# A change to a kernel

A Trainium2 kernel in raw Bass. Each change is traced through the code before it is run; then its result is given, and at the end why.

## The inputs

The reference program's inputs, by name, type and shape:

~~~text
x: float32 [6250, 256]
src: int32 [100000]
dst: int32 [100000]
L0_gnn_Wl1: float32 [256, 256]
L0_gnn_Wr1: float32 [256, 256]
L0_gnn_att1: float32 [4, 64]
L0_gnn_b1: float32 [256]
L0_gnn_Wl2: float32 [256, 256]
L0_gnn_Wr2: float32 [256, 256]
L0_gnn_att2: float32 [4, 64]
L0_gnn_b2: float32 [256]
L1_gnn_W: float32 [8, 256, 32]
L1_gnn_a: float32 [8, 64]
~~~

## The kernel

This version passes the check below. Parts that the changes do not touch are left out, as marked.

~~~python
from contextlib import ExitStack
import concourse.bass as bass
from concourse import mybir
P = 128
GI = 16
Q = 4
K4 = GI // Q
ATT0 = K4 - 1
D = 256
ROW = D + 8
WIN = 9 * GI - 1
BIG = 1e30
# ... lines 13 to 20 left out
DVE = mybir.EngineType.DVE
PE = mybir.EngineType.PE
# ... lines 23 to 31 left out
def gnn_program(nc, x, src, dst, wl1, wr1, att1, b1, wl2, wr2, att2, b2, w_gat, a_gat, out):
    N = out.shape[0]
    CHUNKS = dst.shape[0]
    TILES = x.shape[0] // P
    ITEMS = CHUNKS + TILES - 1
    NG = ITEMS // GI
    NB, BS = cut(ITEMS)
    CB, CS = cut(CHUNKS)
    assert NG % 2 == 0 and NG >= 4 and N % P and TILES >= 4
    FB = 4
    LAST = N - (TILES - 1) * P
    tab = [nc.dram_tensor(f"table{l}", (TILES * P, ROW), F32, kind="Internal").ap() for l in range(3)]
    hx_dram = nc.dram_tensor("hx_dram", (TILES * P, D), F32, kind="Internal").ap()
    idx_dram = nc.dram_tensor("idx_dram", (NG, P, GI), I32, kind="Internal").ap()
    rel_dram = nc.dram_tensor("rel_dram", (ITEMS, P), BF16, kind="Internal").ap()
    key_dram = nc.dram_tensor("key_dram", (ITEMS * P + 2,), F32, kind="Internal").ap()
    flag_dram = nc.dram_tensor("flag_dram", (ITEMS, 4 * P), F32, kind="Internal").ap()
    with ExitStack() as ctx:
        def sb(name, shape, dt=F32):
            return ctx.enter_context(nc.sbuf_tensor(name, shape, dt))
        def psum(name, shape):
            return ctx.enter_context(nc.psum_tensor(name, shape, F32))
        def sem(name):
            return ctx.enter_context(nc.semaphore(name))
        x3 = sb("x3", [P, TILES, 3, D], BF16)
        s3 = x3[:].rearrange("p t s c -> p (t s c)")[:, 0:TILES * 3 * WIN].rearrange("p (t s c) -> p t s c", t=TILES, s=3)
        scratch_words = 23 * NB * P // 2 + max(ITEMS, P) + 3 * 64
# ... lines 59 to 65 stand in the diff
        iota_row = sb("iota_row", [P, P])
        iota_part = sb("iota_part", [P, 1])
        eps_col = sb("eps_col", [P, 1])
        ones_b = sb("ones_b", [P, 1], BF16)
        ones_row = sb("ones_row", [P, P])
        zeros = sb("zeros", [P, 8])
        idx = sb("idx", [P, 2, GI], I32)
        DT = sb("DT", [P, 2, GI * P], BF16)
        spare = DT[:, 0, :]
        wtmp1, b_rest = spare[:, 0:2 * D].bitcast(F32), spare[:, 4 * D:6 * D].bitcast(F32)
        b_high, b_mid, bias3, ones_bf = (spare[:, o:o + n] for o, n in ((2 * D, D), (3 * D, D), (6 * D, D), (7 * D, P)))
# ... lines 77 to 83 stand in the diff
        peak = sb("peak", [P, P])
        mT = sb("mT", [P, P])
        cT = sb("cT", [P, P])
        me = sb("me", [P, P])
        lin = sb("lin", [P, P])
        dif = sb("dif", [P, P])
        span_row = sb("span_row", [1, 2, 2, 8 * (GI + 1)])
        end_row = sb("end_row", [1, 2, 8 * (GI + 1)])
# ... lines 92 to 94 left out
        fr = sb("fr", [P, 3, 8])
# ... lines 96 to 98 left out
        attpad = sb("attpad", [P, 2, P // Q + ATT0])
        g_at = [0]
        def in_g(*shape):
# ... lines 102 to 104 left out
            a = G[:].rearrange("p b i r -> p (b i r)")[:, g_at[0]:g_at[0] + words]
            g_at[0] += words
            return a if len(shape) == 1 else a.rearrange("p (a c) -> p a c", a=shape[0])
        W = sb("W", [P, 2, 544])
# ... lines 109 to 119 left out
        own = in_g(4, ROW)
# ... lines 121 to 125 left out
        assert g_at[0] <= 2 * GI * ROW
        xls = sb("xls", [P, 2, ROW])
        pool_pad = sb("pool_pad", [P, 8])
        pZ = psum("pZ", [P, 2, 512])
        pS = psum("pS", [P, 4, 512])
        pL = psum("pL", [P, 512])
        pM = psum("pM", [P, 512])
        pX, pR = pS[:, 0:2], pS[:, 2:4]
        pSum = [pS[:, 2, 0:D], pS[:, 3, 0:D], pL[:, 0:D], pM[:, 0:D]]
# ... lines 135 to 150 left out
        KI = max(ITEMS, P)
# ... lines 152 to 155 left out
        cmp = x3[:].rearrange("p t s r -> p (t s r)") if CB * ITEMS <= TILES * 3 * D else sb("cmp", [P, CB * ITEMS], BF16)[:]
        cmp = cmp[0:CS, 0:CB * ITEMS].rearrange("p (j k) -> p j k", j=CB)
# ... lines 158 to 218 left out
        zt_done = sem("zt_done")
        relu_done = sem("relu_done")
        wg_done = sem("wg_done")
        added = sem("added")
        seg_done = sem("seg_done")
# ... lines 224 to 236 left out
        m_ready = sem("m_ready")
# ... lines 238 to 244 left out
        drop_ready = sem("drop_ready")
# ... lines 246 to 255 left out
        def tally():
# ... lines 257 to 259 left out
            def up(signal, n=1):
                c = of(signal)
                if c is None:
                    c = [signal, 0]
                    seen.append(c)
                c[1] += n
                return c[1]
# ... lines 267 to 274 left out
            return up, settle, state
# ... lines 276 to 288 left out
        def weighed(i, b, second, late):
            if i < GI // 2:
                return (b, i + GI // 2) if late else None
            return (1 - b, i - GI // 2) if second else None
# ... lines 293 to 315 left out
        def pair(t):
# ... lines 317 to 320 left out
            return isinstance(v, int)
        def per_h(ap, H):
            return ap[:, 0:GI * H].rearrange("p (h i) -> p i h", h=H)
        def by_turn(ap, H):
            return ap.rearrange("p (a h k) -> p a h k", a=Q, h=8)[:, :, 0:H, :]
        def heads_first(row):
# ... lines 327 to 342 stand in the diff
                sp.dma_start(ki[0:CS, 0, 0:CB], dst[:, P - 1:P].rearrange("(j p) o -> p (j o)", p=CS)).then_inc(pre_ld, 16)
            def weights(l):
                if l > 0:
                    sp.wait_ge(mm_done, l * TILES)
                    sp.wait_ge(xr_ready, l * TILES)
                    sp.wait_ge(self_ready, l * TILES)
# ... lines 349 to 365 left out
            def attention_blocks(l):
                att = (att1, att2)[l]
                with nc.allow_non_contiguous_dma(reason="256 attention weights as columns"):
                    for h in range(4):
                        r, q = h % 2, h // 2
                        sp.dma_start(attpad[r * 64:(r + 1) * 64, q, ATT0 + K4 * h:ATT0 + 1 + K4 * h],
                                     att[h:h + 1, :].rearrange("o c -> c o")).then_inc(att_in, 16)
            def rows(t):
                return bass.ds(t * P, P)
            def node_loads(l, *more):
# ... lines 376 to 408 left out
                else:
                    tiles(sp, (load, 0), (store, 4 + l), *more, apart=APART if l == 0 else 0)
# ... lines 411 to 413 left out
            def group_loads(l):
                H = heads(l)
                def body(gh, b):
                    G1 = gh * 2 + (b + l * NG)
                    k0 = (gh * 2 + b) * GI
# ... lines 419 to 421 left out
                    sp.dma_start(idx[:, b, :], idx_dram[bass.ds(gh * 2 + b, 1)].rearrange("o p i -> p (o i)")).then_inc(idx_in[b], 16)
                    sp.dma_start(DT[:, b, :], rel_dram[bass.ds(k0, GI), :].rearrange("k e -> (k e)").partition_broadcast(P)).then_inc(relb_in[b], 16)
# ... lines 424 to 426 left out
                    if l == 2:
                        for h in range(H):
                            sp.dma_start(flags[h * GI:(h + 1) * GI, b].rearrange("p f e -> p (f e)"),
                                         flag_dram[bass.ds(k0, GI), :]).then_inc(flags_in[b], 16)
                    else:
                        of_group = flag_dram[bass.ds(k0, GI), :].rearrange("(k a) f -> a k f", a=Q)
                        for a in range(Q):
                            for h in range(H):
                                at_h = a * (P // Q) + h * K4
                                sp.dma_start(flags[at_h:at_h + K4, b].rearrange("p f e -> p (f e)"), of_group[a]).then_inc(flags_in[b], 16)
                    with nc.allow_non_contiguous_dma(reason="one flag of each chunk, for each head"):
                        for r, (f, e) in enumerate(((2, P - 1), (3, 0))):
                            of = flag_dram[bass.ds(k0, GI), f * P + e:f * P + e + 1].rearrange("k o -> o k")
                            for h in range(H):
# ... lines 441 to 453 left out
            def indices(t, b, h):
                if static(t) and t == REL_STORED:
                    sp.wait_ge(pre_v, PV_REL)
                    sp.dma_start(rel_dram.rearrange("(b p) e -> p b e", p=BS), relbf).then_inc(pre_rel, 16)
                    flat = key_dram[1:1 + ITEMS * P].rearrange("(b p e) -> p b e", p=BS, e=P)
                    sp.dma_start(flat, key).then_inc(pre_key, 16)
                    sp.dma_start(key_dram[0:1], zeros[0:1, 0:1]).then_inc(pre_key, 16)
                    sp.dma_start(key_dram[1 + ITEMS * P:2 + ITEMS * P], zeros[0:1, 0:1]).then_inc(pre_key, 16)
                if static(t) and t == SHIFTED:
                    sp.wait_ge(pre_key, 48)
                    sp.wait_ge(pre_act, 3)
                    sp.dma_start(prev, key_dram[0:ITEMS * P].rearrange("(b p e) -> p b e", p=BS, e=P)).then_inc(pre_shift, 16)
                    sp.dma_start(nxt, key_dram[2:2 + ITEMS * P].rearrange("(b p e) -> p b e", p=BS, e=P)).then_inc(pre_shift, 16)
# ... lines 467 to 486 left out
        def _(pool):
# ... lines 488 to 496 left out
            for b in range(NB):
                for to, frm in ((g_dst, dst), (g_src, src)):
                    nc.gpsimd.indirect_dma_start(
                        out=to[:, b, :], out_offset=None, in_=frm,
                        in_offset=bass.IndirectOffsetOnAxis(ap=ki[0:BS, 0, b:b + 1], axis=0)).then_inc(pre_gather, 16)
            def carry_wait(word=0):
                nc.gpsimd.tensor_tensor(pool_pad[:, word:word + 1], zeros[:, 0:1], zeros[:, 0:1], ALU.add)
            def node_pool(l):
                def clear(t, b, h):
# ... lines 506 to 509 left out
                    if l == 2:
                        nc.gpsimd.tensor_copy(s3[:, bass.ds(t, 1), :, :].rearrange("p o s c -> p (o s c)"),
                                              zeros[:, 0:1].to_broadcast([P, 3 * WIN])).then_inc(s3_zero, 1)
                    nc.gpsimd.tensor_copy(acc[:, bass.ds(t, 1), :].rearrange("p o r -> p (o r)"),
                                          zeros[:, 0:1].to_broadcast([P, ROW])).then_inc(acc_zero, 1)
                def rest(t, b, h):
# ... lines 516 to 519 left out
                    nc.gpsimd.tensor_tensor(r1[:, b, :], xr[:, b, :], part(t, 0), ALU.subtract).then_inc(rest_done, 1)
                def low(t, b, h):
                    pool.wait_ge(middle_done, t + 1)
                    carry_wait(3)
                    nc.gpsimd.tensor_tensor(part(t, 2), r1[:, b, :], part(t, 1), ALU.subtract).then_inc(split_done, 1)
# ... lines 525 to 548 left out
            def gathers(l):
                nc.gpsimd.sem_inc(slots_free, (2 * GI, 2 * GI - 7, 1)[l])
                def body(gh, b):
                    pool.wait_ge(idx_in[b], 16)
                    take(pool, (idx_in[b], 16))
                    for i in range(GI):
# ... lines 555 to 557 left out
                        nc.gpsimd.indirect_dma_start(
                            out=G[:, b, i, :], out_offset=None, in_=tab[l],
                            in_offset=bass.IndirectOffsetOnAxis(ap=idx[:, b, i:i + 1], axis=0)).then_inc(landed[b][i], 16)
# ... lines 561 to 568 left out
        def _(act):
            act.wait_ge(pre_pe, 2)
            for b in range(NB):
                ins = nc.scalar.activation(t_row[0:1, b * BS:(b + 1) * BS], pX[0:1, b // FB, (b % FB) * BS:(b % FB + 1) * BS], ACT.Copy)
            ins.then_inc(pre_act, 1)
            def indices(t, b, h):
                if static(t) and t == REL_COPIED:
                    act.wait_ge(pre_pe, 3)
                    for k in range(NB):
                        ins = nc.scalar.activation(rel_items[:, k * BS:(k + 1) * BS], turned_block(k), ACT.Copy)
                    ins.then_inc(pre_act, 1)
                if static(t) and t == SRC_COPIED:
                    act.wait_ge(pre_pe, 4)
                    for k in range(NB):
                        ins = nc.scalar.activation(src_items[:, k * BS:(k + 1) * BS], turned_block(k), ACT.Copy)
                    ins.then_inc(pre_act, 1)
                if static(t) and t == LAST_COPIED:
                    act.wait_ge(pre_pe, 5)
                    for k in range(NB):
                        ins = nc.scalar.activation(last_items[:, k * BS:(k + 1) * BS], turned_block(k), ACT.Copy)
                    ins.then_inc(pre_act, 1)
            def node_act(l):
# ... lines 591 to 605 left out
                def root(t, b, h):
                    if b % 2:
                        return
                    n = pair(t)
# ... lines 610 to 612 left out
                def turned(t, b, h):
# ... lines 614 to 617 left out
                    nc.scalar.activation(hT[:, b, :], pZ[:, b, 0:D], ACT.Copy).then_inc(ht_ready, 1)
                def products(t, b, h):
# ... lines 620 to 629 left out
                    if l == 1:
                        nc.scalar.activation(selfs[:, bass.ds(t, 1), :].rearrange("p o h -> p (o h)"), pX[:, b, D:D + 4], ACT.Copy)
                    if l == 2:
                        nc.scalar.activation(s_all[:, bass.ds(t, 1), :].rearrange("p o h -> p (o h)"), pX[:, b, ROW:ROW + 8], ACT.Copy)
                    width = ROW if l == 2 else D + 4
                    nc.scalar.activation(xls[:, b, 0:width], pX[:, b, 0:width], ACT.Copy).then_inc(xls_ready, 1)
                    if l == 0:
                        nc.scalar.activation(xr[:, b, :], pR[:, b, 0:D], ACT.Copy)
                        nc.scalar.activation(part(t, 0), pR[:, b, 0:D], ACT.Copy).then_inc(xr_ready, 1)
                def middle(t, b, h):
                    act.wait_ge(rest_done, t + 1)
                    nc.scalar.activation(part(t, 1), r1[:, b, :], ACT.Copy).then_inc(middle_done, 1)
                def part0(t, b, h):
                    act.wait_ge(mm_done, t + (TILES + 1))
                    nc.scalar.activation(part(t, 0), pR[:, b, 0:D], ACT.Copy).then_inc(p0_ready, 1)
                def part1(t, b, h):
                    act.wait_ge(sub1_done, t + 1)
                    nc.scalar.activation(part(t, 1), pR[:, b, 0:D], ACT.Copy).then_inc(p1_ready, 1)
                def part2(t, b, h):
                    act.wait_ge(sub2_done, t + 1)
                    nc.scalar.activation(part(t, 2), pR[:, b, 0:D], ACT.Copy).then_inc(xr_ready, 1)
                def self_rise(t, b, h):
# ... lines 652 to 654 left out
                    nc.scalar.activation(reluT[:, b, :], pL[:, 0:D], ACT.Relu).then_inc(self_relu, 1)
# ... lines 656 to 671 left out
            def edge_act(l):
                H = heads(l)
                def linear(r):
                    if l == 2:
                        nc.scalar.activation(per_h(lin, 8), G[:, r, :, D:ROW], ACT.Copy).then_inc(lin_ready, 1)
                    else:
                        nc.scalar.activation(by_turn(lin[:], 8), G[:, r, :, D:ROW].rearrange("p (k a) h -> p a h k", a=Q), ACT.Copy).then_inc(lin_ready, 1)
                up, settle, state = tally()
                def body(gh, b, first, second, late):
                    c = 1 - b
                    for i in range(GI):
                        if second and i == 0 and l == 2:
                            before = landed_need(l, gh if b == 1 else gh - 1)
                            before = before if static(before) else act.snap(before)
# ... lines 686 to 710 stand in the diff
                                to = end_row[0:1, r, 0:H * (GI + 1)].rearrange("o (h k) -> o h k", h=H)[:, :, 1 - r:GI + 1 - r]
                                if l == 2:
                                    ins = nc.scalar.activation(to, ends.rearrange("o (h k) -> o h k", h=H), ACT.Copy)
                                else:
# ... lines 715 to 723 stand in the diff
                        linear(b)
                    if b == 0 or not second:
                        settle(act)
                groups(l, act, body, state)
            for l in range(3):
                node_act(l)
# ... lines 730 to 732 left out
        def _(pe):
            pe.wait_ge(pre_v, PV_CMP)
            pe.wait_ge(pre_ones, 1)
            for b in range(NB):
                for j in range(CB):
                    mm = nc.tensor.matmul(pM[0:BS, b:b + 1], cmp[:, j, b * BS:(b + 1) * BS], ones_b[0:CS, 0:1],
                                          start=(j == 0), stop=(j == CB - 1))
            mm.then_inc(pre_pe, 1)
            pe.wait_ge(pre_v, PV_COL)
            def row_turn(bank, colf):
                for b in range(NB):
                    mm = nc.tensor.transpose(bank[0:1, b // FB, (b % FB) * BS:(b % FB + 1) * BS], colf(b), ident[0:BS, 0:BS])
                return mm
            def block_turn(tile):
                for k in range(NB):
                    mm = nc.tensor.transpose(turned_block(k), tile[:, k, :], ident[0:BS, 0:BS])
                return mm
# ... lines 750 to 762 left out
            def node_pe(l):
# ... lines 764 to 779 left out
                def turn_h(t, b, h):
# ... lines 781 to 788 left out
                    for q in range(2):
                        mm = nc.tensor.transpose(pZ[:, two, q * P:(q + 1) * P], hbuf[:, b, q * P:(q + 1) * P], ident[:])
                    mm.then_inc(h_turned, 1)
                def products(t, b, h):
# ... lines 793 to 800 left out
                    for q in range(2):
                        mm = nc.tensor.matmul(pX[:, b, 0:width], hT[:, b, q * P:(q + 1) * P], W[:, q, 0:width],
                                              start=(q == 0), stop=(q == 1))
                    if l < 2:
                        for q in range(2):
                            mm = nc.tensor.matmul(pR[:, b, 0:D], hT[:, b, q * P:(q + 1) * P], W[:, q, D + 4:2 * D + 4],
                                                  start=(q == 0), stop=(q == 1))
                    mm.then_inc(mm_done, 1)
# ... lines 809 to 816 left out
                def self_sum(t, b, h):
# ... lines 818 to 821 left out
                    for q in range(2):
                        half = slice(q * P, (q + 1) * P)
                        for n in range(3):
                            nc.tensor.matmul(pL[:, half], x3[:, bass.ds(t, 1), n, half].rearrange("p o c -> p (o c)"), ident_b,
                                             start=(n == 0), stop=False)
                        mm = nc.tensor.matmul(pL[:, half], xls[:, b, half], ident[:], is_transpose=True, start=False, stop=True)
                    mm.then_inc(self_z, 1)
                def self_score(t, b, h):
# ... lines 830 to 833 left out
                    for q in range(2):
                        mm = nc.tensor.matmul(pM[:, 0:4], reluT[:, b, q * P:(q + 1) * P], att_column(q), start=(q == 0), stop=(q == 1))
                    mm.then_inc(self_scored, 1)
# ... lines 837 to 844 left out
            def edge_pe(l):
                H = heads(l)
# ... lines 847 to 852 left out
                up, settle, state = tally()
                settled = {3: wg_done, 4: added, 5: relu_done, 7: scan_done, 9: carry_ready, 10: dif_ready, 11: dt_ready, 12: fx_ready, 13: lin_ready,
                           14: logits_copied}
                def body(gh, b, first, second, late):
                    k0 = (gh * 2 + b) * GI
                    c = 1 - b
                    here = pe.snap(landed_need(l, gh)) if first and l < 2 else None
                    tk = []
                    def load_tiles():
                        tk.extend(nc.values_load_multi_w_load_instructions(
                            t_row[0:1, bass.ds(k0 + len(tk), 4)], engines=(PE,), min_val=0, max_val=TILES - 1,
                            skip_runtime_bounds_check_because="t_k is a tile number by construction")[1])
                    if first:
                        load_tiles()
# ... lines 867 to 873 stand in the diff
                            for s in range(3):
                                mm = nc.tensor.matmul(pL[:, 0:P], s3[:, bass.ds(tk[i], 1), s, GI - 1 - i:9 * GI - 1 - i].rearrange("p o c -> p (o c)"),
                                                      moving, start=(i == 0 and s == 0), stop=False)
                                if freed and s == 0:
                                    mm.then_inc(slots_free, 1)
                            return
                        for q in range(2):
                            half = slice(q * P, (q + 1) * P)
                            for s in range(3):
                                mm = nc.tensor.matmul(z_slot(i)[:, half], x3[:, bass.ds(tk[i], 1), s, half].rearrange("p o c -> p (o c)"),
                                                      moving, start=(s == 0), stop=False)
                                if freed and q == 0 and s == 0:
                                    mm.then_inc(slots_free, 1)
# ... lines 887 to 932 stand in the diff
                        if at:
                            opening, closing = not late and i < GI // 2 + 4, not second and i >= GI // 2 - 2
                            if i == GI // 2 and not late:
                                pe.wait_ge(wg_done, up(wg_done))
                            if i % 2 == 0 and not opening:
                                pe.wait_ge(added, up(added))
                            if i % 2 and not closing:
                                pe.wait_ge(wg_done, up(wg_done))
                            nc.tensor.matmul(pS[:, i % 4, 0:ROW], Dm[:, i % 8, :], G[:, at[0], at[1], :], start=True, stop=True).then_inc(seg_done, 1)
                        if first and i % 4 == 3 and i + 1 < GI:
# ... lines 943 to 945 left out
                    if not second and b == 1:
# ... lines 947 to 953 left out
        def _(dve):
# ... lines 955 to 969 left out
            for j in range(CB):
                ins = v.tensor_scalar(cmp[:, j, :], kbig[0:CS, 0:ITEMS], kf[0:CS, j:j + 1], None, ALU.is_gt)
# ... lines 972 to 974 left out
            v.tensor_copy(ones_row[:], ident[:, 0:1].to_broadcast([P, P]))
            dve.wait_ge(pre_pe, 1)
            pre(v.tensor_copy(ki[0:BS, 0, 0:NB], pM[0:BS, 0:NB]))
            pre(v.tensor_copy(kf[0:BS, 0:NB], ki[0:BS, 2, 0:NB]))
            pre(v.tensor_tensor(kf[0:BS, 0:NB], kf[0:BS, 0:NB], pM[0:BS, 0:NB], ALU.subtract), PV_COL)
            tcol = cols[0:BS, 0:NB]
            pre(v.tensor_scalar(tcol, kf[0:BS, 0:NB], float(P), None, ALU.mult))
            for a in (F1, B1, mT, dif, carry_in, fr, flags):
                v.memset(a[:], 0.0)
            v.memset(span_row[:], -BIG)
            v.memset(end_row[:], -BIG)
            def indices(t, b, h):
# ... lines 987 to 993 left out
                if t == OWN + 2:
                    pre(v.tensor_tensor(rel, dstf, tcol.unsqueeze(2).to_broadcast([BS, NB, P]), ALU.subtract))
# ... lines 996 to 999 left out
                if t == OWN + 5:
                    pre(v.tensor_tensor(nxt, nxt, key, ALU.mult))
                if t == OWN + 6:
                    pre(v.scalar_tensor_tensor(rel, rel, 1.0, nxt, ALU.add, ALU.mult))
# ... lines 1004 to 1007 left out
                if t == OWN + 9:
                    pre(v.scalar_tensor_tensor(key, dstf, 1.0, nxt, ALU.add, ALU.mult), PV_REL)
# ... lines 1010 to 1012 left out
                if t == FLAGS + 1:
                    pre(v.tensor_scalar(flg[:, :, 0, :], dstf, -1.0, BIG, ALU.add, ALU.mult))
                if t == FLAGS + 2:
                    pre(v.tensor_tensor(dstf, key, nxt, ALU.is_equal))
                if t == FLAGS + 3:
                    pre(v.tensor_scalar(flg[:, :, 1, :], dstf, -1.0, BIG, ALU.add, ALU.mult))
# ... lines 1019 to 1026 left out
            def clear_sums():
# ... lines 1028 to 1030 left out
                pre(v.memset(acc_mem[:, 0:TILES * ROW], 0.0), PV_END)
# ... lines 1032 to 1036 left out
            def column_sums(l, q, s):
                H = heads(l)
                o = D + 8 * s
                wtmp = tmp[:, 0, :] if l == 0 else wtmp1
                wlink(v.tensor_tensor(wtmp, W[:, q, 0:D], attb[:, s, :], ALU.mult))
                wlink(v.tensor_reduce(W[:, q, o:o + H], wtmp.rearrange("p (h c) -> p h c", h=H), AX.X, ALU.add))
                if l < 2:
                    wlink(v.tensor_scalar(W[:, q, o:o + H], W[:, q, o:o + H], SLOPE, None, ALU.mult))
            def bias_rows():
                v.memset(ones_bf, 1.0)
                wlink(v.tensor_copy(b_high, bias[:]))
                wlink(v.tensor_tensor(b_rest, bias[:], b_high, ALU.subtract))
                wlink(v.tensor_copy(b_mid, b_rest))
                wlink(v.tensor_tensor(b_rest, b_rest, b_mid, ALU.subtract))
                wlink(v.tensor_scalar(bias3, b_high, ident[:, 0:1], None, ALU.mult))
                wlink(v.scalar_tensor_tensor(bias3, b_mid, ident[:, 1:2], bias3, ALU.mult, ALU.add))
                wlink(v.scalar_tensor_tensor(bias3, b_rest, ident[:, 2:3], bias3, ALU.mult, ALU.add))
            def first_weights():
# ... lines 1055 to 1057 left out
                v.tensor_scalar(att_pos, attb[:, 0, :], 1.0 - SLOPE, None, ALU.mult).then_inc(w_ready, 1)
            def identities():
                v.tensor_copy(ident_b, ident[:])
                v.tensor_scalar(minus_b, ident[:], -1.0, None, ALU.mult).then_inc(w_ready, 1)
            def scale_attention(l):
                dve.wait_ge(att_in, 64 * (l + 1))
                v.tensor_scalar(attpad[:], attpad[:], 1.0 - SLOPE, None, ALU.mult).then_inc(att_ready, 1)
            def node_dve(l):
                H = heads(l - 1)
                HT = H * TILES
                of_nodes = nd.rearrange("p s n -> p (s n)")
                den1, e0, rd, wn, wx, top = (of_nodes[:, s * HT:(s + 1) * HT].rearrange("p (t h) -> p t h", h=H) if s < 3 or l < 3 else None
# ... lines 1070 to 1074 left out
                def denominators(some, nth):
                    den = acc[:, some, D:D + H]
                    e0_, rd_, wn_, wx_ = (None if a is None else a[:, some, :] for a in (e0, rd, wn, wx))
                    den1_, top_, mine = den1[:, some, :], None if top is None else top[:, some, :], selfs[:, some, :]
                    if l < 3:
                        m = acc[:, some, D + 4:D + 8]
                        dlink(v.tensor_scalar(e0_, den, 0.0, None, ALU.is_equal))
                        dlink(v.scalar_tensor_tensor(wn_, e0_, -BIG, m, ALU.mult, ALU.add))
                        dlink(v.tensor_tensor(top_, wn_, mine, ALU.max))
                        v.tensor_tensor(wx_, mine, top_, ALU.subtract)
                        v.tensor_tensor(wn_, wn_, top_, ALU.subtract).then_inc(merge_in, 1)
# ... lines 1086 to 1104 left out
                def merged_two(t, b, h):
# ... lines 1106 to 1109 left out
                    def by_head(ap):
                        return ap.rearrange("p n (h c) -> p n h c", h=H)
# ... lines 1112 to 1116 left out
                    if l == 3:
                        v.tensor_tensor(by_head(tmp[:, of, :]), by_head(num), spread_heads(rd), ALU.mult).then_inc(acc_read, n)
                    else:
# ... lines 1120 to 1123 left out
                        v.tensor_tensor(by_head(tmp[:, of, :]), by_head(num), spread_heads(wn), ALU.mult).then_inc(node_step, n)
# ... lines 1125 to 1128 left out
                def merged(t, b, h):
# ... lines 1130 to 1135 left out
                    if l == 3:
                        v.tensor_tensor(hv(to), hv(num), of_tile(rd, t), ALU.mult).then_inc(acc_read, 1)
                        return
                    dve.wait_ge(own_in[b], (h + (l - 1) * (HALF[b] if b < 2 else 0) + 1) * 16)
                    v.tensor_tensor(hv(own[:, b, 0:D]), hv(own[:, b, 0:D]), of_tile(wx, t), ALU.mult)
                    v.tensor_tensor(hv(to), hv(num), of_tile(wn, t), ALU.mult).then_inc(node_step, 1)
# ... lines 1142 to 1156 left out
                def finish(t, b, h):
                    if b % 2:
                        return
                    n = pair(t)
# ... lines 1161 to 1166 left out
                    v.scalar_tensor_tensor(to[:, :, 1], small[:, 1, b:b + n, 0], -1.0, to[:, :, 0], ALU.mult, ALU.mult).then_inc(var_ready, n)
# ... lines 1168 to 1174 left out
                def self_add(t, b, h):
                    dve.wait_ge(self_scored, t + 1)
                    dve.wait_ge(xls_ready, t + (TILES + 1))
                    mine = selfs[:, bass.ds(t, 1), :].rearrange("p o h -> p (o h)")
                    v.tensor_tensor(mine, pM[:, 0:4], mine, ALU.add).then_inc(self_ready, 1)
                def self_score(t, b, h):
# ... lines 1181 to 1186 left out
                    v.scalar_tensor_tensor(z, z, 0.0, att_pos, ALU.max, ALU.mult).then_inc(self_step, 1)
# ... lines 1188 to 1190 left out
                    v.tensor_tensor(selfs[:, bass.ds(t, 1), :].rearrange("p o h -> p (o h)"), zsum[:, b, 0:4], xls[:, b, D:D + 4],
                                    ALU.add).then_inc(self_ready, 1)
                def own_rest(t, b, h):
                    if static(t) and t < OWN:
                        if t > 1:
                            dve.wait_ge(split_done, t - 1)
                        v.tensor_tensor(r1[:, b, :], xr[:, b, :], part(t, 0), ALU.subtract).then_inc(rest_done, 1)
                def own_low(t, b, h):
                    if static(t) and t < OWN:
                        dve.wait_ge(middle_done, t + 1)
                        v.tensor_tensor(part(t, 2), r1[:, b, :], part(t, 1), ALU.subtract).then_inc(split_done, 1)
# ... lines 1202 to 1211 left out
                if l == 2:
# ... lines 1213 to 1220 left out
                    slink(v.tensor_tensor(s_all, s_all, rows_of(0), ALU.subtract), 2)
                    slink(v.tensor_copy(rows_of(1), s_all), 3)
                    v.tensor_tensor(rows_of(2), s_all, rows_of(1), ALU.subtract).then_inc(split_done, 1)
            n_den = [0]
            def edge_dve(l):
                H = heads(l)
                RW = H * (GI + 1)
                HG = P
                def by_head(row):
                    return row[0:1, 0:RW].rearrange("o (h k) -> o h k", h=H)
                if l > 0:
                    dve.wait_ge(acc_zero, l * TILES)
                    v.memset(end_row[:], -BIG).then_inc(pre_acc, 1)
# ... lines 1234 to 1239 left out
                if l == 0:
# ... lines 1241 to 1243 left out
                    pre(v.tensor_copy(pS[:, :, IOTA:IOTA + P], iota_row[:].unsqueeze(1).to_broadcast([P, 4, P])))
                up, settle, state = tally()
                def body(gh, b, first, second, late):
                    c = 1 - b
                    k0 = (gh * 2 + b) * GI
                    last_group = static(gh) and gh == NG // 2 - 1 and b == 1
                    tq = {}
                    def load_tiles(n):
                        tq.update(zip(range(n, n + 4), nc.values_load_multi_w_load_instructions(
                            t_row[0:1, bass.ds(k0 + (n - 3 * GI // 2 - 4), 4)], engines=(DVE,), min_val=0, max_val=TILES - 1,
                            skip_runtime_bounds_check_because="t_k is a tile number by construction")[1]))
                    def acc_at(n):
                        return acc[:, bass.ds(tq[n], 1), :].rearrange("p o r -> p (o r)")
                    def link(ins):
                        up(dve_link)
                        ins.then_inc(dve_link, 1)
                    def linked():
                        if up(dve_link, 0):
                            dve.wait_ge(dve_link, up(dve_link, 0))
                    def add(n):
                        dve.wait_ge(seg_done, up(seg_done))
                        linked()
                        link(v.tensor_tensor(acc_at(n), acc_at(n), pS[:, n % 4, 0:ROW], ALU.add))
                    if late:
                        load_tiles(0)
                    for s in range(GI // 2):
                        adds = late if s < 6 else second
                        p = (s + 1) % (GI // 2)
                        at = weighed(2 * p, b if p else c, second, late if p else second)
                        if adds:
                            add(2 * s)
                        if at:
                            rel = rel_items[:, bass.ds(k0 + (2 * s + 2 - 3 * GI // 2), 2)]
                            numbers = pS[:, 2 * s % 4, IOTA:IOTA + P] if adds else iota_row[:]
                            ins = v.tensor_tensor(Dm[:, 2 * p % 8:2 * p % 8 + 2, :], numbers.unsqueeze(1).to_broadcast([P, 2, P]),
                                                  rel.unsqueeze(2).to_broadcast([P, 2, P]), ALU.is_equal)
                            if adds:
                                ins.then_inc(added, 1)
                        if adds:
                            add(2 * s + 1)
                            if s == 3 and not at:
                                linked()
                                v.memset(Fout[:], 0.0).then_inc(added, 1)
                            if s == 5 and not second:
                                linked()
                                v.memset(end_row[:], -BIG).then_inc(edge_done, 1)
                        if at:
                            if p == GI // 4:
                                dve.wait_ge(ex_ready, up(ex_ready))
                            for k in range(2):
                                row = G[:, at[0], at[1] + k, :]
                                gv = row[:, 0:D].rearrange("p (h d) -> p h d", h=H)
                                ins = v.tensor_tensor(gv, gv, row[:, D:D + H].unsqueeze(2).to_broadcast([P, H, D // H]), ALU.mult)
                            ins.then_inc(wg_done, 1)
                        if late and s in (1, 3):
                            load_tiles(2 * s + 2)
                        if second and s == 4:
                            load_tiles(3 * GI // 4)
                        if second and s == 0:
                            dve.wait_ge(logits_ready, up(logits_ready))
                            dve.wait_ge(flags_in[c], up(flags_in[c], 16 * (3 * H if l == 2 else (Q + 2) * H)))
                            if l == 2:
                                link(v.scalar_tensor_tensor(cT[:], cT[:], SLOPE, cT[:], ALU.mult, ALU.max))
                                linked()
# ... lines 1308 to 1310 left out
                        if second and s == 1:
                            dve.wait_ge(rows_ready, up(rows_ready))
                            v.tensor_tensor_scan(Fout[0:1, 0:RW], span_row[0:1, c, 0, 0:RW], end_row[0:1, 0, 0:RW], -BIG, ALU.add, ALU.max)
                            link(v.tensor_tensor_scan(Bout[0:1, 0:RW][:, ::-1], span_row[0:1, c, 1, 0:RW][:, ::-1], end_row[0:1, 1, 0:RW][:, ::-1],
                                                      -BIG, ALU.add, ALU.max))
                            v.tensor_tensor(peak[0:HG, :], F1[0:HG, ::-1], B1[0:HG, :], ALU.max)
                            linked()
                            for r, row in enumerate((by_head(Fout)[:, :, 0:GI], by_head(Bout)[:, :, 1:GI + 1])):
                                if l == 2:
                                    ins = v.tensor_copy(carry_in[32 * r:32 * r + 1, :].rearrange("o (h k) -> o h k", h=H), row)
                                else:
                                    ins = v.tensor_copy(heads_first(carry_in[32 * r:32 * r + 1, :]), in_turns(row))
                            ins.then_inc(carry_ready, 1)
                        if second and s == 2:
                            dve.wait_ge(carry_turned, up(carry_turned))
                            link(v.scalar_tensor_tensor(peak[0:HG, :], flags[0:HG, c, 2, :], pM[0:HG, 256:257], peak[0:HG, :], ALU.add, ALU.max))
                            linked()
                            link(v.scalar_tensor_tensor(mT[0:HG, :], flags[0:HG, c, 3, :], pM[0:HG, 257:258], peak[0:HG, :], ALU.add, ALU.max))
                            linked()
                            v.tensor_tensor(dif[0:HG, :], cT[0:HG, :], mT[0:HG, :], ALU.subtract).then_inc(dif_ready, 1)
                        if second and s == 3:
                            dve.wait_ge(m_ready, up(m_ready))
                            top = me[0:1, :].rearrange("o (h i) -> o h i", h=8)[:, :, 0] if l == 2 else heads_first(me[0:1, :])[:, :, 0, 0]
                            link(v.tensor_tensor(fr[0:1, 0, 0:H], by_head(end_row[:, 0])[:, :, 0], top, ALU.subtract))
                            if l < 2:
                                last = last_items[:, bass.ds(k0 - GI, GI)].rearrange("p (k a) -> p k a", a=Q)
                                v.tensor_tensor(G[:, c, :, D + 4:ROW].rearrange("p (k a) h -> p k a h", a=Q),
                                                me[:].rearrange("p (a h k) -> p k a h", a=Q, h=8)[:, :, :, 0:4],
                                                last.unsqueeze(3).to_broadcast([P, K4, Q, 4]), ALU.mult)
                            linked()
                            v.tensor_scalar(fr[0:1, 1, 0:H], fr[0:1, 0, 0:H], 0.0, None, ALU.min).then_inc(drop_ready, 1)
                            v.tensor_copy(by_head(end_row[:, 0])[:, :, 0], by_head(Fout)[:, :, GI]).then_inc(flags_free, 1)
                        if second and s == 5:
                            dve.wait_ge(resc_ready, up(resc_ready))
                            linked()
                            a = acc_at(3 * GI // 4)
                            ah = a[:, 0:D].rearrange("p (h d) -> p h d", h=H)
                            v.tensor_tensor(ah, ah, resc[:, 0:H].unsqueeze(2).to_broadcast([P, H, D // H]), ALU.mult)
                            link(v.tensor_tensor(a[:, D:D + H], a[:, D:D + H], resc[:, 0:H], ALU.mult))
                        if s == 6 and first and not last_group:
# ... lines 1351 to 1358 left out
                    if b == 0 or not second:
                        linked()
# ... lines 1361 to 1372 left out
REL_TURNED, REL_COPIED, REL_STORED = OWN + 11, OWN + 11, OWN + 12
SRC_TURNED, SRC_COPIED, SHIFTED = OWN + 13, OWN + 13, OWN + 16
FLAGS = OWN + 18
FLAGS_STORED, LAST_TURNED, LAST_COPIED = FLAGS + 11, FLAGS + 10, FLAGS + 10
APART = FLAGS + 12
W_IN = [48, 112, 192]
# ... lines 1379 to 1384 stand in the diff
    from concourse.bass_utils import run_bass_kernel_spmd
    x = np.asarray(inputs["x"])
    src, dst = np.asarray(inputs["src"]), np.asarray(inputs["dst"])
    n, e = x.shape[0], src.shape[0]
    tiles, chunks, _ = sizes(n, e)
    xp = np.zeros((tiles * P, D), x.dtype)
# ... lines 1391 to 1405 left out
~~~

## The check

Each version is built for the chip and then run in the instruction-level simulator with its race detector on. The run must end, and the outputs must be finite and agree with the reference within bounds. A version can fail by a data race, a semaphore race, a deadlock, NaN or inf, wrong values, a read of memory that it has not written, or a refusal by the build. The simulator fills memory that was never written with NaN and refuses most reads of bytes that still belong to an earlier tile. The race detector takes semaphore waits and drains, with what follows from them, as order. Queue order serves between TensorE's matmuls and transposes, except in the row-tile case below; on another engine it does not order a compute instruction's write after an earlier compute instruction's read, whatever the distance. It also counts as data races, when nothing orders them, two engines on one PSUM bank and 32-partition quadrant, reads included; two matmuls from different row tiles of one tiling mode into one bank and quadrant; and two Pool instructions in which different Q7 cores both read or both write the same 16 partitions, the cores being counted from each operand's start partition. A wait on an engine's compute instruction covers its earlier compute instructions. Most reads of SBUF or PSUM bytes last written under another tensor's name are refused, padding included.

## Change 1, to the kernel above

~~~diff
--- before.py
+++ after.py
@@ -59,7 +59,7 @@
         acc_mem = sb("acc_mem", [P, max(TILES * ROW, scratch_words)])
         acc = acc_mem[:, 0:TILES * ROW].rearrange("p (t r) -> p t r", r=ROW)
         G = sb("gathered", [P, 2, GI, ROW])
-        rel_items = sb("rel_items", [P, ITEMS])
+        rel_items = sb("rel_items", [P, ITEMS], BF16)
         last_items = sb("last_items", [P, ITEMS], BF16)
         t_row = sb("t_row", [1, ITEMS], I32)
         ident = sb("ident", [P, P])
@@ -77,7 +77,7 @@
         Dm = sb("Dm", [P, 8, P])
         src_items = Dm[:].rearrange("p n e -> p (n e)")[:, 0:ITEMS].bitcast(I32)
         s_all = Dm[:].rearrange("p n e -> p (n e)")[:, 0:8 * TILES].rearrange("p (t h) -> p t h", h=8)
-        reluT = sb("reluT", [P, 5, D])
+        reluT = sb("reluT", [P, 3 * 2, D])
         flags = sb("flags", [P, 2, 4, P])
         F1 = sb("F1", [P, P])
         B1 = sb("B1", [P, P])
@@ -327,16 +327,23 @@
             return row.rearrange("o (a h k) -> o h k a", a=Q, h=8)[:, 0:4]
         def in_turns(ap):
             return ap.rearrange("o h (k a) -> o h k a", a=Q)
+        def relu_pair(i):
+            pair = 1 if i % Q > 1 else i // Q % 2 * 2
+            return reluT[:, 2 * pair:2 * pair + 2, :].rearrange("p i c -> p (i c)")
         def relu_slot(i):
-            return reluT[:, 4 if i % (2 * Q) == Q else i % Q, :]
+            return relu_pair(i)[:, i % 2 * D:(i % 2 + 1) * D]
         def part(t, n):
             return x3[:, bass.ds(t, 1), n, :].rearrange("p o c -> p (o c)")
         def att_column(q):
             return attpad[:, q, ATT0:ATT0 + 4 * K4].rearrange("p (h k) -> p h k", k=K4)[:, :, 0]
         def turned_block(k):
             return (pL, pM)[k // FB][:, k % FB * BS:(k % FB + 1) * BS]
+        def z_pair(i):
+            return pZ[:, i // 2 % 2, 0:2 * D]
         def z_slot(i):
-            return pZ[:, i % 2, 0:D]
+            return z_pair(i)[:, i % 2 * D:(i % 2 + 1) * D]
+        def after(l):
+            return LOGITS if l < 2 else 0
         @block.sync
         def _(sp):
             with nc.allow_non_contiguous_dma(reason="one column of dst, once"):
@@ -686,25 +693,25 @@
                             for n in range(GI):
                                 act.wait_ge(landed[c][n], before)
                             linear(c)
-                        if second and i == 0:
+                        if second and i == 2 * after(l):
                             act.wait_ge(logits_done, up(logits_done))
                             nc.scalar.activation(cT[:], pL[:, 0:P], ACT.Copy).then_inc(logits_ready, 1)
                             nc.scalar.activation(first_row[:, 0:1], DT[:, c, 0:1], ACT.Copy).then_inc(logits_copied, 1)
-                        if second and i == 6:
+                        if second and i == 6 + after(l):
                             act.wait_ge(dif_turned, up(dif_turned))
                             if l == 2:
                                 nc.scalar.activation(G[:, c, :, D:ROW], per_h(pM[:, P:2 * P], H), ACT.Exp).then_inc(ex_ready, 1)
                             else:
                                 nc.scalar.activation(G[:, c, :, D:D + H].rearrange("p (k a) h -> p a h k", a=Q), by_turn(pM[:, P:2 * P], H),
                                                      ACT.Exp).then_inc(ex_ready, 1)
-                        if second and i == 9:
+                        if second and i == 9 + after(l):
                             act.wait_ge(fx_spread, up(fx_spread))
                             nc.scalar.activation(resc[:, 0:H], pM[:, 264:264 + H], ACT.Identity, scale=first_row[:, 0:1],
                                                  bias=first_row[:, 1:2]).then_inc(resc_ready, 1)
-                        if first and l < 2:
+                        if first and l < 2 and i % 2:
                             act.wait_ge(zt_done, up(zt_done))
-                            nc.scalar.activation(relu_slot(i), z_slot(i), ACT.Relu).then_inc(relu_done, 1)
-                        if second and i == 2:
+                            nc.scalar.activation(relu_pair(i), z_pair(i), ACT.Relu).then_inc(relu_done, 1)
+                        if second and i == 2 + after(l):
                             act.wait_ge(ends_turned, up(ends_turned))
                             for r in range(2):
                                 ends = pM[0:1, r * P:(r + 1) * P]
@@ -715,9 +722,9 @@
                                     ins = nc.scalar.activation(in_turns(to), heads_first(ends), ACT.Copy)
                             ins.then_inc(rows_ready, 1)
                             nc.scalar.activation(first_row[:, 1:2], DT[:, c, 0:1], ACT.Copy, scale=-1.0, bias=1.0).then_inc(dt_free, 1)
-                        if second and i == 6:
+                        if second and i == 6 + after(l):
                             nc.scalar.activation(me[:], pM[:, 0:P], ACT.Copy).then_inc(m_ready, 1)
-                        if second and i == 7:
+                        if second and i == 7 + after(l):
                             act.wait_ge(drop_ready, up(drop_ready))
                             nc.scalar.activation(fr[0:1, 2, 0:H], fr[0:1, 1, 0:H], ACT.Exp).then_inc(fx_ready, 1)
                     if first and l < 2:
@@ -867,7 +874,7 @@
                     def expand(i, freed):
                         if i == 0:
                             pe.wait_ge(dt_ready, up(dt_ready))
-                        if l < 2 and i % Q != 1 and (second or i >= 2):
+                        if l < 2 and i % 2 == 0 and (i >= Q or second and i < LOGITS + 1):
                             pe.wait_ge(relu_done, up(relu_done))
                         moving = DT[:, b, i * P:(i + 1) * P]
                         if l == 2:
@@ -887,46 +894,48 @@
                             if q == 0:
                                 pe.wait_ge(landed[b][i], here)
                             mm = nc.tensor.matmul(z_slot(i)[:, half], G[:, b, i, half], ident[:], is_transpose=True, start=False, stop=True)
-                        mm.then_inc(zt_done, 1)
+                        if i % 2:
+                            mm.then_inc(zt_done, 1)
                     def scores(k, more):
-                        pe.wait_ge(relu_done, up(relu_done, more))
+                        if more:
+                            pe.wait_ge(relu_done, up(relu_done, more))
                         for q in range(2):
                             for a in range(Q):
                                 nc.tensor.matmul(pL[a * (P // Q):(a + 1) * (P // Q), 0:P], attpad[:, q, ATT0 - k:ATT0 - k + P // Q],
                                                  relu_slot(Q * k + a)[:, q * P:(q + 1) * P], start=(k == 0 and q == 0), stop=False)
                     for i in range(GI):
                         freed = (l < 2 or i % 4 == 0) and (late if i <= GI // 2 else second)
-                        if second and i == 6:
+                        if second and i == 6 + after(l):
                             pe.wait_ge(dif_ready, up(dif_ready))
                             nc.tensor.transpose(pM[:, P:2 * P], dif[:], ident[:])
                             nc.tensor.transpose(pM[:, 0:P], mT[:], ident[:]).then_inc(dif_turned, 1)
                         if first and l < 2:
                             expand(i, freed)
-                        if second and i == 0:
+                        if second and i == after(l):
                             if l < 2:
                                 scores(K4 - 1, 1 if first else 2)
                             pe.wait_ge(lin_ready, up(lin_ready))
                             nc.tensor.matmul(pL[:, 0:P], lin[:], ident[:], is_transpose=True,
                                              start=False, stop=True).then_inc(logits_done, 1)
-                        if first and l < 2 and i > 0 and i % Q == 0:
-                            if second and i == Q:
+                        if first and l < 2 and i > Q and i % Q == 2:
+                            if second and i == Q + 2:
                                 pe.wait_ge(logits_copied, up(logits_copied))
-                            scores(i // Q - 1, 1)
-                        if second and not first and i == 1:
+                            scores(i // Q - 1, 0)
+                        if second and not first and i == after(l) + 1:
                             pe.wait_ge(logits_copied, up(logits_copied))
                         if first and l == 2:
                             if second and i == 0:
                                 pe.wait_ge(logits_copied, up(logits_copied))
                             expand(i, freed)
                         if second:
-                            if i == 2:
+                            if i == 2 + after(l):
                                 pe.wait_ge(scan_done, up(scan_done))
                                 nc.tensor.transpose(pM[0:1, 0:P], F1[:, 0:1], ident[:])
                                 nc.tensor.transpose(pM[0:1, P:2 * P], B1[:, 0:1], ident[:]).then_inc(ends_turned, 1)
-                            if i == 4:
+                            if i == 4 + after(l):
                                 pe.wait_ge(carry_ready, up(carry_ready))
                                 nc.tensor.matmul(pM[:, 256:258], carry_in[:], ident[:, 0:33:32], start=True, stop=True).then_inc(carry_turned, 1)
-                            if i == 8:
+                            if i == 8 + after(l):
                                 pe.wait_ge(fx_ready, up(fx_ready))
                                 nc.tensor.matmul(pM[:, 264:264 + H], ones_row[:], fr[:, 2, 0:H], start=True, stop=True).then_inc(fx_spread, 1)
                         at = weighed(i, b, second, late)
@@ -1379,6 +1388,7 @@
 W_STEPS = [6, 12, 27]
 EARLY = 4
 IOTA = 288
+LOGITS = 1
 def kernel(**inputs):
     import numpy as np
     import concourse.bacc as bacc
~~~

### Trace

1. The diff in order:
- `rel_items` becomes BF16 (ACT writes it, DVE compares it).
- `reluT` goes from 5 to 6 rows of D.
- `relu_pair`, `relu_slot`, `z_pair` and `z_slot` change slots: a pair of items now shares one `pZ` bank and one third of `reluT`. `after(l)` is 1 for l < 2, else 0.
- ACT: the `logits_done` step moves from 0 to 2, the others from 2, 6, 7, 9 to 3, 7, 8, 10. Relu runs once per pair, at odd i.
- PE: `relu_done` waits, `zt_done` increments and `scores` places change. The logits, ends, carry, dif and fx steps move from i = 0, 2, 4, 6, 8 to 1, 3, 5, 7, 9 for l < 2.
- `LOGITS = 1` is added.

2. Is BF16 enough for `rel_items`? The values are positions inside a tile of 128 or small markers. The same numbers already travel through `rel_dram`, which is BF16, and integers to 256 are exact. ACT writes SBUF from PSUM, and DVE converts on read. Closed.

3. Space: `reluT` grows by 1024 bytes per partition, while `rel_items` shrinks by 2*ITEMS. The full sum cannot be formed, and the growth is small.

4. `pZ` slots: `z_pair(i)` is bank i//2 % 2, columns 0:512, exactly 2 KiB. Items 0,1 use bank 0; 2,3 bank 1; 4,5 bank 0; 14,15 bank 1. Does `start=(s == 0)` for the second item destroy the first? The Trainium skill's PSUM page says that the flag clears the bits of the bank, not data. Each half's three matmuls and its closing transpose sit in one q pass, so each group is finished before the next start. Closed.

5. `relu_done` counts, l < 2. ACT gives one at i = 1, 3, ..., 15, 8 a group. PE takes one at i = 4, 6, 8, 10, 12, 14, which is 6 in the first group. In the next group i = 0 takes the 7th (pair 12,13, bank 0, about to be written) and `scores(K4 - 1, 1)` at i = 1 the 8th (pair 14,15, bank 1, written from i = 2). The last body with `second` has no expand, and `scores(..., 2)` takes both. `zt_done` is 8 against 8. The counts balance.

6. `reluT` reuse. Pairs by item: 0,1 -> 0; 2,3 -> 1; 4,5 -> 2; 6,7 -> 1; 8,9 -> 0; 10,11 -> 1; 12,13 -> 2; 14,15 -> 1. `scores(0)` at i = 6 reads pairs 0 and 1, and the wait at i = 6 is the second of the group, so both are written. ACT overwrites pair 1 only after `zt_done` of i = 7, which PE issues after `scores(0)`. `scores(1)` at 10 and `scores(2)` at 14 repeat this before 11 and 15. `scores(3)` at i = 1 reads pairs 2 and 1; ACT rewrites them after i = 5 and i = 3. Every rewrite is ordered.

7. `pL`: the logits transpose is at PE i = 1, ACT copies at its i = 2 and raises `logits_copied`, and PE takes it at i = 6 before `scores(0)` restarts the bank. No conflict.

8. Can the shifted chain deadlock? DVE s = 0 needs `logits_ready` from ACT i = 2, from PE i = 1. PE i = 1 itself needs `wg_done` of s = 0, raised before that block. PE i = 3 needs `scan_done` from s = 0; ACT i = 3 follows and feeds s = 1; PE i = 5 feeds `carry_turned` for s = 2; PE i = 7 raises `dif_turned` before its wait on `wg_done` of s = 3, which needs `ex_ready`. PE i = 9 needs `fx_ready` from ACT i = 8, from DVE s = 3. PE i = 12 needs `added` of s = 6, after `resc_ready` from ACT i = 10, which needs only PE i = 9. No cycle. The settle lines are left out; each printed wait on a shifted signal comes at an i below its entry in `settled`.

9. What did the moved waits cover besides their own operand? `fx_ready` was taken at PE i = 8, in front of that iteration's segment matmul `nc.tensor.matmul(pS[:, i % 4, 0:ROW], Dm[:, i % 8, :], G[:, at[0], at[1], :], ...)`. Now it is taken at i = 9. At i = 8 with `second`, `weighed` gives (1 - b, 0), so the matmul reads `G[:, c, 0, 0:ROW]`, columns D+4:ROW included.

10. Who writes these columns? In DVE's `if second and s == 3` block, for l < 2, `v.tensor_tensor(G[:, c, :, D + 4:ROW]..., me[:]..., last..., ALU.mult)` writes them for all 16 items, after `m_ready`. The block comes after `ins.then_inc(wg_done, 1)` of the same s = 3 (p = 4, items 0 and 1 of c). So that `wg_done` does not cover this write. Then `drop_ready`, and through ACT `fx_ready`, does.

11. Late groups: at i = 8 `opening = not late and i < GI // 2 + 4` is False, so PE takes `added`. That is the increment of DVE s = 4, issued after the s = 3 block, so the write is covered.

12. The second group (`second` true, `late` false): at i = 8 `opening` is True, so `added` is skipped. The only wait there is `if i == GI // 2 and not late: pe.wait_ge(wg_done, up(wg_done))`. For s = 0, 1, 2 `weighed` returns None without `late`, so the first `wg_done` is the s = 3 one, before the write. `expand(8)` takes the third `relu_done` of the group, ACT's i = 5 relu, which precedes `m_ready` at ACT i = 7. `landed[b][8]` is Pool's load of another item. `dif_ready` at i = 7 belongs to s = 2.

13. Is the order restored another way? `fx_ready` is now awaited in iteration 9, after matmul 8 is issued, and nothing in iteration 8 follows from `drop_ready`. DVE's write of `G[:, c, 0, D+4:ROW]` and PE's read of it have no order. Matmul 9 is covered by the wait at i = 9. For l = 2, `after` is 0 and this write does not exist.

14. Forecast: the pair slots, the counts and the progress hold. The first fault met is in the second group of layer 0: segment matmul i = 8 reads four columns of `G` that DVE writes after the only signal PE awaited. The missing edge does not depend on the schedule, so the race detector should report a data race; stale maxima in one item would be the consequence.

Verdict before the run: it fails with a data race (chance of passing: 4 in 100).

### Result

The version failed with a data race.

~~~text
RaceCondition: Single-core race (core 0)
WRITE(gathered) without proper synchronization with prior op READ(gathered) which is PE instruction #629, but this WRITE is only synchronized with PE instructions through #620.
Prior Instruction I-5778 :  PE Matmult wait:S[wg_done]>=1 out=[dt.float32@pS_set:[[2048, 128], [1, 264]]] in=[dt.float32@gathered_set:[[8448, 128], [1, 264]], dt.float32@Dm_set:[[1024, 128], [1, 128]]] start_tensor_calc=True stop_tensor_calc=True tile_size=(128, 128) tile_position=(0, 0)  update:S[seg_done]++1
Current Instruction I-18952 : DVE TensorTensor out=[dt.float32@gathered_set+260:[[8448, 128], [264, 16], [1, 4]]] in=[dt.float32@me_set:[[128, 128], [1, 4], [32, 4], [4, 4]], dt.bfloat16@last_items_set:[[832, 128], [1, 16], [0, 4]]] op=AluOpType.mult 
~~~

## Trying a fix

Steps 12 and 13 found it. PE #629, with `wg_done` >= 1, reads row 0 of `gathered`, columns 0 to 263; I-18952 writes from 260, synchronized only through PE #620. The read needs `fx_ready` first, so that wait belongs back in iteration 8.

~~~diff
--- before.py
+++ after.py
@@ -936,5 +936,5 @@
                                 pe.wait_ge(carry_ready, up(carry_ready))
                                 nc.tensor.matmul(pM[:, 256:258], carry_in[:], ident[:, 0:33:32], start=True, stop=True).then_inc(carry_turned, 1)
-                            if i == 8 + after(l):
+                            if i == 8:
                                 pe.wait_ge(fx_ready, up(fx_ready))
                                 nc.tensor.matmul(pM[:, 264:264 + H], ones_row[:], fr[:, 2, 0:H], start=True, stop=True).then_inc(fx_spread, 1)
~~~

`fx_ready` follows ACT's wait for `drop_ready`, which covers the write of `G`, so segment matmul 8 reads finished maxima. No count changes. ACT's i = 8 step needs only DVE s = 3, fed by PE i = 7, so the earlier wait closes no cycle; the `pM` reads at ACT i = 7 are also covered. The remaining risk lies in left-out lines or a fault hidden behind this early race. Chance of passing: 87 in 100.

The patched version passed the check.

The run confirms that the `fx_ready` wait at i = 8 orders the write of `G` before matmul 8 and closes no cycle; the patched version was not run on a chip. The patch cures the fault. It gives up the change's shift of the fx step for l < 2, while the other four PE shifts and the pair slots stay. In late groups `added` already ordered the write, so the wait there only restores the earlier order.

## Why change 1 failed

By the check's rule, a wait on an engine's compute instruction covers its earlier compute instructions, and none that the engine issues later. `wg_done` comes before the write in s = 3; `fx_ready`, taken ahead of matmul 8 before the change, comes after it.

A chip would be harmed (not run): the Trainium skill's architecture page says engines run in parallel and synchronize only through semaphores, so the matmul can sum columns that do not yet hold the maxima.

The trace in hindsight. The trace's forecast of the data race was right. Steps 9 to 13 decided it. Step 11's count holds: i = 12 takes `added` of s = 6, so a late i = 8 takes s = 4. Step 14's "stale maxima" is false: the gather rewrites whole rows of `G`, so before the DVE write those four columns hold what the gathered table row brought. Step 8 reads the keys of `settled` as loop indices, which is a guess: `wg_done` has key 3 yet is awaited up to i = 15. Step 2's claim about the values rests partly on left-out lines. The patched version keeps the pair slots and the logits, ends, carry and dif shifts, which settles the doubts of steps 4 to 7 for the simulator, and those of step 8 for these four shifts.

To carry over. When a semaphore wait moves to a later loop trip, list every instruction that now comes ahead of it and every earlier access on the signalling chain that conflicts with one of them. Then check in every kind of group, above all the opening ones where other waits are skipped, that some remaining order puts each such access first.
